# A change to a kernel

A Trainium2 kernel in raw Bass for eight cores. Each change is traced through the code before it is run; then its result is given, and at the end why.

## The inputs

From the reference program:

~~~python
kernel_name = 'mk_prb_d1_jaxref_2048_fada21'
def setup_inputs(seed: int = 0):
    np.random.seed(seed)
    _w = jnp.asarray
    def _L0_attn_setup():
        import jax, jax.numpy as jnp
        import numpy as np
        H = 2048
        I = 4096
        N = 128
        HEADS = 64
        P = 64
        K = 4
        CHUNK = 256
        DT_MIN, DT_MAX = (0.0, 100.0)
        EPS = 1e-05
        def segsum(x):
            T = x.shape[-1]
            cs = jnp.cumsum(x, axis=-1)
            d = cs[..., :, None] - cs[..., None, :]
            mask = jnp.tril(jnp.ones((T, T), dtype=bool))
            return jnp.where(mask, d, -jnp.inf)
        key = jax.random.key(seed)
        ks = jax.random.split(key, 8)
        return {'hidden_states': jax.random.normal(ks[0], (2, 4096, H), jnp.float32), 'in_proj_w': jax.random.normal(ks[1], (2 * (I + N) + HEADS, H), jnp.float32) * 0.02, 'conv_w': jax.random.normal(ks[2], (I + 2 * N, 1, K), jnp.float32) * 0.2, 'conv_b': jax.random.normal(ks[3], (I + 2 * N,), jnp.float32) * 0.02, 'dt_bias': jax.random.uniform(ks[4], (HEADS,), jnp.float32), 'A_log': jnp.log(jax.random.uniform(ks[5], (HEADS,), jnp.float32, 1.0, 16.0)), 'D': jnp.ones((HEADS,), jnp.float32), 'norm_w': jnp.ones((I,), jnp.float32), 'out_proj_w': jax.random.normal(ks[6], (H, I), jnp.float32) * 0.02}
    _L0_attn_in = _L0_attn_setup()
    def _L0_ffn_setup():
        import jax, jax.numpy as jnp
        import numpy as np
        D = 2048
        H_TOTAL = 8192
        E = 8
        K = 2
        HE = H_TOTAL // E
        B, S = (2, 2048)
        key = jax.random.key(seed)
        ks = jax.random.split(key, 8)
        scale_up = 1.0 / np.sqrt(D)
        scale_dn = 1.0 / np.sqrt(HE)
        return {'x': jax.random.normal(ks[0], (B, S, D), dtype=jnp.float32), 'Wg1': jax.random.normal(ks[1], (E, D), dtype=jnp.float32) * 0.02, 'Wg2': jax.random.normal(ks[2], (E, E), dtype=jnp.float32) * 0.2, 'Wup': jax.random.uniform(ks[3], (E, HE, D), dtype=jnp.float32, minval=-scale_up, maxval=scale_up), 'bup': jax.random.uniform(ks[4], (E, HE), dtype=jnp.float32, minval=-scale_up, maxval=scale_up), 'Wdown': jax.random.uniform(ks[5], (E, D, HE), dtype=jnp.float32, minval=-scale_dn, maxval=scale_dn), 'bdown': jax.random.uniform(ks[6], (E, D), dtype=jnp.float32, minval=-scale_dn, maxval=scale_dn)}
    _L0_ffn_in = _L0_ffn_setup()
    _d = {
        "L0_attn_hidden_states": _L0_attn_in["hidden_states"],
        "L0_attn_in_proj_w": _L0_attn_in["in_proj_w"],
        "L0_attn_conv_w": _L0_attn_in["conv_w"],
        "L0_attn_conv_b": _L0_attn_in["conv_b"],
        "L0_attn_dt_bias": _L0_attn_in["dt_bias"],
        "L0_attn_A_log": _L0_attn_in["A_log"],
        "L0_attn_D": _L0_attn_in["D"],
        "L0_attn_norm_w": _L0_attn_in["norm_w"],
        "L0_attn_out_proj_w": _L0_attn_in["out_proj_w"],
        "L0_ffn_Wg1": _L0_ffn_in["Wg1"],
        "L0_ffn_Wg2": _L0_ffn_in["Wg2"],
        "L0_ffn_Wup": _L0_ffn_in["Wup"],
        "L0_ffn_bup": _L0_ffn_in["bup"],
        "L0_ffn_Wdown": _L0_ffn_in["Wdown"],
        "L0_ffn_bdown": _L0_ffn_in["bdown"],
    }
    _x0 = _d["L0_attn_hidden_states"]
    _d["L0_attn_hidden_states"] = jax.random.normal(jax.random.fold_in(jax.random.key(seed), 1), (8, 2048, 2048), dtype=_x0.dtype)
    del _x0
    return _d
~~~

## The kernel

This version passes the check below. Parts that the changes do not touch are left out, as marked.

~~~python
import contextlib
import numpy as np
import concourse.bass as bass
import concourse.mybir as mybir
from concourse.bass_utils import run_bass_kernel_spmd
F32 = mybir.dt.float32
BF16 = mybir.dt.bfloat16
I32 = mybir.dt.int32
AF = mybir.ActivationFunctionType
ALU = mybir.AluOpType
AX = mybir.AxisListType
T = 2048
# ... lines 13 to 19 left out
CH = 128
NCH = T // CH
# ... lines 22 to 29 left out
NBLK = (2 * T + EXP * 127) // 128
# ... lines 31 to 41 left out
class Kernel:
# ... lines 43 to 45 left out
    def sem(self, name):
        return self.stack.enter_context(self.nc.semaphore(name))
# ... lines 48 to 51 left out
    def sb(self, name, shape, dt, scope=None, side=None):
        st = scope if scope is not None else self.stack
        if side is None:
            return st.enter_context(self.nc.sbuf_tensor(name, list(shape), dt))
        return st.enter_context(self.nc.sbuf_tensor(name, list(shape), dt, side=side))
    def build(self):
# ... lines 58 to 77 left out
        self.tril_h = self.din("tril", [128, 128])
        self.bdn_h = self.din("bdn", [EXP, D])
        self.negHE_h = self.din("negHE", [24, 8 * CH])
        self.one3_h = self.din("one3", [3, CH])
# ... lines 82 to 86 left out
        self.csA_h = self.dint("csA", [NCH, 3, NH, CH], BF16)
        self.csB_h = self.dint("csB", [NCH, NH, 3, CH], BF16)
# ... lines 89 to 95 left out
        self.id16 = self.sb("id16", [128, 128], BF16)
        self.tril = self.sb("tril_s", [128, 128], F32)
# ... lines 98 to 109 left out
        self.pall = self.stack.enter_context(nc.psum_tensor("psumAll", [128, 4096], F32))
        self.pb = [self.pall[:, i * 512:(i + 1) * 512] for i in range(8)]
# ... lines 112 to 143 left out
    def scan_inputs(self):
# ... lines 145 to 150 left out
        self.gg = [carve(256, True) for b in range(2)]
        self.w16 = [carve(128) for b in range(2)]
        self.dl = [carve(CH)[0:27] for b in range(4)]
        self.dr = [carve(1024)[0:27] for b in range(3)]
# ... lines 155 to 167 left out
        self.s_x = [self.sem(f"xc_loaded{b}") for b in range(2)]
# ... lines 169 to 175 left out
    def load_cols(self, e, fs):
        b = fs % 2
        e.dma_start(self.ea[b], self.eag_h[0, fs]).then_inc(self.s_cst[b], 16)
        e.dma_start(self.gg[b], self.eag_h[1, fs]).then_inc(self.s_cst[b], 16)
        e.dma_start(self.w16[b], self.w_h[fs]).then_inc(self.s_cst[b], 16)
    def load_dl(self, e, k):
        fs, c = divmod(k, NCH)
        e.dma_start(self.dl[k % 4][0:24, :],
                    self.csB_h[c, fs * 8:fs * 8 + 8].rearrange("h i l -> (h i) l")
                    ).then_inc(self.s_dl[k % 4], 16)
    def load_dr(self, e, k):
        fs, c = divmod(k, NCH)
        e.dma_start(self.dr[k % 3][24:27, :].rearrange("i (h l) -> i h l", h=8),
                    self.csA_h[c, :, fs * 8:fs * 8 + 8, :]).then_inc(self.s_dr[k % 3], 16)
    def load_x(self, e, g):
        fs, cq = divmod(g, 4)
        t0 = (cq % 2) * 512
        e.dma_start(self.xc[g % 2].rearrange("p (j x) -> p j x", j=4),
                    self.xg_h[4 * fs:4 * fs + 4, cq // 2, :, t0:t0 + 512].rearrange(
                        "j p x -> p j x")).then_inc(self.s_x[g % 2], 16)
    def load_z(self, e, k):
        fs, c = divmod(k, NCH)
        e.dma_start(self.z16[k % 3],
                    self.zs_h[c * CH:(c + 1) * CH, fs * 512:(fs + 1) * 512]
# ... lines 200 to 202 left out
        for y, sem, c in ((ya, self.s_ya[b], t), (yb, self.s_yb[b], NTT + t)):
# ... lines 204 to 208 left out
    def phase1(self):
        nc, pb = self.nc, self.pb
        st = contextlib.ExitStack()
# ... lines 212 to 226 left out
        s_x = [self.sem(f"x_loaded{b}") for b in range(3)]
# ... lines 228 to 249 left out
        def sync(e):
            e.dma_start(xt[0][:, :], self.x_h[0:128, :]).then_inc(s_x[0], 16)
            e.dma_start(wg1v, self.wg1_h.rearrange("p (k e) -> p k e", k=KT)).then_inc(s_c, 16)
            e.dma_start(self.idf[:, :], self.idf_h).then_inc(s_c, 16)
            for t in range(1, 3):
                e.dma_start(xt[t][:, :], self.x_h[t * 128:(t + 1) * 128, :]).then_inc(s_x[t], 16)
# ... lines 256 to 261 left out
            for t in range(NTT):
                if t + 3 < NTT:
                    e.wait_ge(s_ap, t + 1)
                    e.dma_start(xt[t % 3][:, :], self.x_h[(t + 3) * 128:(t + 4) * 128, :]
                                ).then_inc(s_x[t % 3], 16)
# ... lines 267 to 277 left out
        def pool(e):
            e.dma_start(self.id16[:, :], self.idf_h).then_inc(s_i16, 16)
# ... lines 280 to 285 left out
        def vector(e):
            def stats(t):
                e.wait_ge(s_x[t % 3], 16 * (t // 3 + 1))
# ... lines 289 to 294 left out
            def nb(t):
                e.wait_ge(s_rs, t + 1)
                e.scalar_tensor_tensor(lnst[:, t * 8 + 4:t * 8 + 5], lnst[:, t * 8:t * 8 + 1],
                                       -1.0, lnst[:, t * 8 + 3:t * 8 + 4],
                                       ALU.mult, ALU.mult).then_inc(s_nb, 1)
# ... lines 300 to 309 left out
            def sub_lo(t):
# ... lines 311 to 314 left out
                e.tensor_tensor(lo[b][:, :], xnf[b][:, :], hi[b][:, :],
                                ALU.subtract).then_inc(s_lo, 1)
# ... lines 317 to 331 left out
            e.tensor_tensor(wsmv[:, :, 72:80], wg1v, wsmv[:, :, 64:72],
                            ALU.subtract).then_inc(s_prep, 1)
# ... lines 334 to 385 left out
        def tensor(e):
            def transposes(t, src, bank, s_in, s_ev, s_out):
                e.wait_ge(s_in, t + 1)
                for j in range(2):
# ... lines 390 to 392 left out
                    for k in range(8):
                        c = 8 * j + k
                        m = e.transpose(pv[:, k * 128:(k + 1) * 128],
                                        src[:, c * 128:(c + 1) * 128], self.id16[:, :])
# ... lines 397 to 441 left out
    def phase2(self):
        nc, pb, pall = self.nc, self.pb, self.pall
        st = contextlib.ExitStack()
# ... lines 445 to 534 left out
        def bc(x, n):
            return x.unsqueeze(2).broadcast_to([128, x.shape[1], n])
        def bm(x, n):
            return x.unsqueeze(1).broadcast_to([128, n, x.shape[1]])
# ... lines 539 to 590 left out
        def conv_bank(n, b2):
            return (0, 2, 5)[conv_set(n)] + b2
        def half_psum(n):
            c0 = conv_bank(n, 0) * 512
            return pall[:, c0:c0 + 1024]
        def sync(e):
# ... lines 597 to 601 left out
            e.dma_start(self.tril[:, :], self.tril_h).then_inc(s_k, 16)
# ... lines 603 to 658 left out
        def pool(e):
# ... lines 660 to 676 left out
            for n in range(1, NHALF):
# ... lines 678 to 690 left out
                if n == 40:
                    e.wait_ge(s_sp, 16 * 24)
                    e.wait_ge(s_gw, 32)
                    for b in range(4):
                        e.dma_start(self.dl[b][24:27, :], self.one3_h).then_inc(self.s_one, 16)
                    for b in range(3):
                        e.dma_start(self.dr[b][0:24, :], self.negHE_h).then_inc(self.s_neg, 16)
# ... lines 698 to 712 left out
        def tensor(e):
            def transposes(n):
# ... lines 715 to 720 left out
                for t in range(8):
                    m = e.transpose(pv[:, t * 128:(t + 1) * 128], src[:, t * 128:(t + 1) * 128],
                                    self.id16[:, :])
# ... lines 724 to 733 left out
            def small(name):
# ... lines 735 to 751 left out
                elif name in ("cs0", "cs1"):
                    e.wait_ge(s_r, r(0, "lm"))
                    m = colsum(self.tril[:, :], int(name[2]))
# ... lines 755 to 766 left out
            def rows_t(n):
# ... lines 768 to 771 left out
                for k in range(8):
                    c = 8 * j + k
                    m = e.transpose(pv[:, k * 128:(k + 1) * 128],
                                    xg[b % 2][:, c * 128:(c + 1) * 128], self.id16[:, :])
                m.then_inc(s_t, 1)
            def hid_t(b):
# ... lines 778 to 780 left out
                for k in range(8):
                    m = e.transpose(pv[:, k * 128:(k + 1) * 128],
                                    h16[b % 2][:, k * 128:(k + 1) * 128], self.id16[:, :])
                m.then_inc(s_h, 1)
            def up(u):
# ... lines 786 to 792 left out
                e.matmul(bank[:, :], self.eqT[:, b:b + 1].broadcast_to([16, 128]),
# ... lines 794 to 804 left out
            for n in range(NHALF):
# ... lines 806 to 810 left out
                for b2 in range(2):
                    t0 = hf * HT + b2 * 512
                    for k in range(KT):
                        m = e.matmul(pb[conv_bank(n, b2)][:, :],
# ... lines 815 to 817 left out
                    if b2 == 0:
# ... lines 819 to 925 left out
        def vector(e):
# ... lines 927 to 929 left out
            def conv(n):
# ... lines 931 to 935 left out
                for kk in (2, 1, 0):
# ... lines 937 to 939 left out
                    if hf == 1:
                        e.wait_ge(s_hl, 4 * j + s)
                        e.scalar_tensor_tensor(
                            cb[:, 0:s], hl[:, 3 - s:3], convw[:, j * 4 + kk:j * 4 + kk + 1],
                            cb[:, 0:s], ALU.mult, ALU.add).then_inc(s_hl, 1)
                    if hf == 1 and kk == 0:
                        e.wait_ge(s_hl, 4 * j + 4)
                    e.scalar_tensor_tensor(
                        cb[:, s:HT], ps[:, 0:HT - s], convw[:, j * 4 + kk:j * 4 + kk + 1],
                        cb[:, s:HT], ALU.mult, ALU.add).then_inc(s_cd, 1)
            def split(name, b):
# ... lines 951 to 956 left out
                e.tensor_tensor(rr[:, 0:512], pb[7][:, :], o[:, 0], ALU.subtract
# ... lines 958 to 961 left out
                e.tensor_tensor(rr[:, 512:1024], rr[:, 0:512], o[:, 1], ALU.subtract
# ... lines 963 to 970 left out
            def top_two():
# ... lines 972 to 978 left out
                e.tensor_tensor(v, ge, cst[:, C_DESC:C_DESC + 128], ALU.mult).then_inc(s_r, 1)
# ... lines 980 to 984 left out
                e.scalar_tensor_tensor(L2, oh1, -1e30, L, ALU.mult, ALU.add).then_inc(s_r, 1)
# ... lines 986 to 990 left out
                e.tensor_tensor(v, ge, cst[:, C_DESC:C_DESC + 128], ALU.mult).then_inc(s_r, 1)
# ... lines 992 to 997 left out
                e.tensor_tensor(dif, m1, m2, ALU.subtract).then_inc(s_r, 1)
            def slot_numbers():
# ... lines 1000 to 1003 left out
                e.tensor_tensor_scan(incl, cst[:, C_KEEP:C_KEEP + 128], totE, 0.0,
                                     ALU.mult, ALU.add).then_inc(s_r, 1)
                w("incl")
                e.tensor_tensor(excl, incl, totE, ALU.subtract).then_inc(s_r, 1)
# ... lines 1008 to 1012 left out
                e.tensor_tensor_scan(binc, cst[:, C_ONE:C_ONE + 8], nb, 0.0,
                                     ALU.mult, ALU.add).then_inc(s_r, 1)
                w("binc")
                e.tensor_tensor(base, binc, nb, ALU.subtract).then_inc(s_r, 1)
                w("base")
                e.scalar_tensor_tensor(et(sbase), bc(base, 16), 128.0, et(excl),
                                       ALU.mult, ALU.add).then_inc(s_r, 1)
# ... lines 1020 to 1024 left out
                e.tensor_tensor(q1, slots, oh1, ALU.mult).then_inc(s_r, 1)
                w("q1")
                e.tensor_reduce(slf[:, 0:16], te(q1), AX.X, ALU.add).then_inc(s_r, 1)
                e.tensor_tensor(q2, slots, oh2, ALU.mult).then_inc(s_r, 1)
# ... lines 1029 to 1032 left out
            def block_keys():
                e.wait_ge(s_ra, ra(0, "th"))
                e.tensor_scalar(self.wts[:, 0:16], th, 0.5, 0.5, ALU.mult, ALU.add
                                ).then_inc(s_r, 1)
                e.tensor_scalar(self.wts[:, 16:32], th, -0.5, 0.5, ALU.mult, ALU.add
                                ).then_inc(s_r, 1)
                w("w2")
                e.tensor_tensor(te(sco), te(oh1), bc(self.wts[:, 0:16], 8), ALU.mult
                                ).then_inc(s_r, 1)
                e.tensor_tensor(te(q1), te(oh2), bc(self.wts[:, 16:32], 8), ALU.mult
# ... lines 1043 to 1047 left out
                e.tensor_tensor(nee, ne8, cst[:, C_EP1:C_EP1 + 8], ALU.mult).then_inc(s_r, 1)
# ... lines 1049 to 1053 left out
                e.tensor_tensor(p3, c3, bm(nee, NBLK), ALU.mult).then_inc(s_r, 1)
# ... lines 1055 to 1057 left out
                e.tensor_scalar(key, eb1, 1.0, None, ALU.subtract).then_inc(s_r, 1)
# ... lines 1059 to 1063 left out
                e.tensor_scalar(nchg, chg, -FAR, FAR, ALU.mult, ALU.add).then_inc(s_r, 1)
                w("nchg")
                e.scalar_tensor_tensor(ix, key, 128.0, nchg, ALU.mult, ALU.add).then_inc(s_r, 1)
# ... lines 1067 to 1069 left out
            def slot_blocks():
                bio = cst[:, C_BIO:C_BIO + NBLK + 1]
                e.tensor_scalar(sdiv, slf, 1.0 / 128, None, ALU.mult).then_inc(s_r, 1)
# ... lines 1073 to 1076 left out
                e.tensor_tensor(oh39, ge40[:, :, 0:NBLK], ge40[:, :, 1:NBLK + 1], ALU.subtract
# ... lines 1078 to 1080 left out
                e.scalar_tensor_tensor(pos, blk1, -128.0, slf, ALU.mult, ALU.add
                                       ).then_inc(s_r, 1)
                e.tensor_scalar(vals[:, :, 0:NBLK], oh39, cst[:, C_PIX:C_PIX + 1], None,
                                ALU.mult).then_inc(s_r, 1)
                for i in range(2):
                    e.tensor_tensor(vals[:, 16 * i:16 * i + 16, NBLK:2 * NBLK],
                                    oh39[:, 16 * i:16 * i + 16, :],
                                    bc(cst[:, C_T16:C_T16 + 16], NBLK), ALU.mult
# ... lines 1089 to 1103 left out
            def expert_bias():
# ... lines 1105 to 1110 left out
                e.scalar_tensor_tensor(self.bup[:, :], buph, cst[0:16, C_LOM:C_LOM + 1], bupf,
                                       ALU.mult, ALU.add).then_inc(s_r, 1)
            def step_sizes():
# ... lines 1114 to 1118 left out
                e.scalar_tensor_tensor(heads(aa), heads(dt), -1.0, bm(eA, NCH),
                                       ALU.mult, ALU.mult).then_inc(s_r, 1)
# ... lines 1121 to 1128 left out
            def gate_u(u):
# ... lines 1130 to 1133 left out
                e.scalar_tensor_tensor(h16[b % 2][:, h * 512:(h + 1) * 512], ut[h], 1.0,
                                       pb[5 + h][:, :], ALU.add, ALU.mult).then_inc(s_uh, 1)
            e.wait_ge(s_k, 128)
            logits_in()
            for n in range(NHALF):
# ... lines 1139 to 1148 left out
                if n == 4:
                    block_keys()
                if n == 5:
                    slot_blocks()
                if n == 6:
                    slot_places()
                    expert_bias()
                if n == small_at["tk"]:
                    slot_tokens()
                    step_sizes()
                if n == small_at["cs0"]:
                    copy_sum("cs0", csS[:, 0:512])
                if n == small_at["cl0"]:
                    copy_sum("cl0", clS[:, 0:512])
                if n == small_at["cs1"]:
                    copy_sum("cs1", csS[:, 512:1024])
                if n == small_at["cl1"]:
                    copy_sum("cl1", clS[:, 512:1024])
                    w("cl1c")
                    e.tensor_tensor(dsx, clS, csS, ALU.subtract).then_inc(s_r, 1)
                if n == 18:
                    e.wait_ge(s_ra, ra(0, "ds"))
                    e.tensor_tensor(by_group(w16s), from_heads(dt), from_heads(dsx), ALU.mult
                                    ).then_inc(s_r, 1)
                    e.tensor_tensor(csm, csS, lnd, ALU.subtract).then_inc(s_r, 1)
                for i, name in enumerate(("A0", "A1", "B0", "B1")):
                    if n == small_at[name]:
                        split(name, i)
        with nc.Block() as block:
            block.tensor(tensor)
            block.vector(vector)
            block.scalar(scalar)
            block.gpsimd(pool)
            block.sync(sync)
        st.close()
    def phase3(self):
        nc, pb, pall = self.nc, self.pb, self.pall
        st = contextlib.ExitStack()
        btok = self.btok
        ea, gg, w16, dl, dr, xc = self.ea, self.gg, self.w16, self.dl, self.dr, self.xc
        hd, z16, zt, y, sq = self.hd, self.z16, self.zt, self.y, self.sq
        s_dl, s_dr, s_x, s_zl, s_hd = self.s_dl, self.s_dr, self.s_x, self.s_zl, self.s_hd
        wz = [self.late, self.sb("wzs1", [128, KT * 512], BF16, st)]
# ... lines 1192 to 1198 stand in the diff
        ygs = [self.sb(f"ygs{b}", [128, 512], BF16, st) for b in range(3)]
        Mt = [self.sb(f"Mt{b}", [128, 1024], BF16, st) for b in range(3)]
        Xd = [self.sb(f"Xd{b}", [128, 512], BF16, st) for b in range(2)]
        yg = [self.sb(f"yg{b}", [128, 512], BF16, st) for b in range(2)]
# ... lines 1203 to 1209 stand in the diff
        s_zt = self.sem("z_tanh")
        s_zs = self.sem("z_gated")
        s_yo = self.sem("yoff_matmul")
        s_st = self.sem("state_matmul")
        s_yd = self.sem("ydiag_matmul")
        s_yt = self.sem("yg_transposed")
        s_e1 = self.sem("yoff_scaled")
        s_xd = self.sem("Xd_done")
        s_df = self.sem("skip_factors")
        s_xD = self.sem("XD_done")
        s_pg = self.sem("state_decayed")
        s_pa = self.sem("state_added")
        s_p16 = self.sem("state_cast")
        s_y = self.sem("y_done")
        s_yg = self.sem("y_gated")
        s_sq = self.sem("y_squared")
        s_nwh = self.sem("nw_halved")
        s_ye = self.sem("ygT_evicted")
        s_ygst = [self.sem(f"ygT_stored{b}") for b in range(3)]
        s_dn = self.sem("down_matmul")
        s_de = self.sem("down_evicted")
        s_ys = [self.sem(f"rows_stored{b}") for b in range(4)]
        NI = 8 * NCH
        NDU = 4 * NBLK
        NZ0 = 2 * NCH
        D0, D1, DQ = 4, 112, 45
        def downs(k):
            if k < D0 or k >= D1:
                return range(0)
            if k < NZ0:
                w = NZ0 - D0
                return range(DQ * (k - D0) // w, DQ * (k - D0 + 1) // w)
            w = D1 - NZ0
            return range(DQ + (NDU - DQ) * (k - NZ0) // w,
                         DQ + (NDU - DQ) * (k - NZ0 + 1) // w)
        def first_downs(k):
            dn = list(downs(k))
            return dn[:(len(dn) + 1) // 2], dn[(len(dn) + 1) // 2:]
        def n_state(k):
            return (k // NCH) * (NCH - 1) + k % NCH
        def n_off(k):
            return (k // NCH) * (NCH - 1) + k % NCH - 1
        def n_decay(k):
            return (k // NCH) * (NCH - 2) + k % NCH - 1
        def hq(x, k):
            fs, c = divmod(k, NCH)
            return x[fs % 2][:, c * 8:c * 8 + 8].unsqueeze(2).broadcast_to([128, 8, PP])
        def hq4(x, k):
            fs, c = divmod(k, NCH)
            return x[fs % 2][:, c * 8:c * 8 + 8].rearrange("p (j h) -> p j h", j=4).unsqueeze(
                3).broadcast_to([128, 4, 2, PP])
        def bth(x):
            return x.rearrange("p (h q) -> p h q", h=8)
        def x_item(k):
            return xc[(k // 4) % 2].rearrange("p (j t c) -> p j t c", j=4, t=4)[:, :, k % 4, :]
        LATE = 7 * NCH + 5
        ring = []
        for k in range(NI):
            d1, d2 = first_downs(k)
            ring += [("d", n) for n in d1 + d2]
            if k >= 1:
                ring.append(("t", k - 1))
        ring.append(("t", NI - 1))
        place = {job: i for i, job in enumerate(ring)}
        def ring_bank(job):
            return pb[6 + place[job] % 2]
        def ring_free(e, job):
            i = place[job]
            if i >= 2:
                kind, n = ring[i - 2]
                if kind == "d":
                    e.wait_ge(s_de, n + 1)
                else:
                    e.wait_ge(s_ye, 4 * (n + 1))
        def sync(e):
            def store_y(k):
                fs, c = divmod(k, NCH)
                e.wait_ge(s_ye, 4 * (k + 1))
                e.dma_start(self.ygt_h[c, :, fs * 512:(fs + 1) * 512], ygs[k % 3][:, :]
                            ).then_inc(s_ygst[k % 3], 16)
            def store_rows(n):
                b, u = divmod(n, 4)
                e.wait_ge(s_de, n + 1)
                e.dma_start(self.ys_h[b * 128:(b + 1) * 128, u * 512:(u + 1) * 512],
                            yst[n % 4][:, :]).then_inc(s_ys[n % 4], 16)
            for b in range(2):
                e.wait_ge(self.s_xst[b], 16 * 32)
            for k in range(NI):
                fs, c = divmod(k, NCH)
                if k % 4 == 0 and k + 4 < NI:
                    if k >= 4:
                        e.wait_ge(s_yd, k)
                    self.load_x(e, k // 4 + 1)
                if c == 4 and fs < 7:
                    if fs >= 1:
                        e.wait_ge(s_y, fs * NCH)
                    self.load_cols(e, fs + 1)
                if k + 2 < NZ0:
                    if k >= 1:
                        e.wait_ge(s_yg, k)
                    self.load_z(e, k + 2)
                for n in downs(k):
                    if n >= 1:
                        store_rows(n - 1)
                    if n % 4 == 0 and n >= 4 and n // 4 + 1 < NBLK:
                        e.wait_ge(s_dn, n)
                        self.load_h(e, n // 4 + 1)
                if k >= 2:
                    store_y(k - 2)
                if k == LATE:
                    e.wait_ge(s_zm, 5 * NCH)
                    for b in range(3):
                        e.wait_ge(s_ygst[b], 16 * len(range(b, 7 * NCH + 1, 3)))
                    e.dma_start(self.ygc0, self.ygt_h[0]).then_inc(self.s_ygc[0], 16)
            store_rows(NDU - 1)
            store_y(NI - 2)
            store_y(NI - 1)
            for b in range(3):
                e.wait_ge(s_ygst[b], 16 * len(range(b, NI, 3)))
            for b in range(4):
                e.wait_ge(s_ys[b], 16 * (NDU // 4))
        def pool(e):
            row = e.alloc_register("last_expert_row3")
# ... lines 1333 to 1343 stand in the diff
                        e.wait_ge(s_dn, n)
                        e.indirect_dma_start(
                            self.w_piece(u), None, self.wdn_h[u],
                            bass.IndirectOffsetOnAxis(self.wi[:, b + 1:b + 2], 0),
                            bounds_check=row, oob_is_err=False).then_inc(self.s_wd[u], 16)
                if k % NCH == 0 and 3 <= k // NCH <= 6:
                    fs = k // NCH + 1
                    e.wait_ge(s_zm, NCH * (fs - 3))
                    e.dma_start(wz[fs % 2][:, :], self.wz_h[fs]).then_inc(self.s_wz[fs % 2], 16)
                if 40 <= k < 112 and k % 3 == 0:
                    n = (k - 40) // 3
                    o, q = divmod(n, 8)
                    cols = slice(q * 2048, (q + 1) * 2048)
                    e.dma_start(self.wob_h[o, :, cols], self.wo_h[1 + o, :, cols]
                                ).then_inc(self.s_wob[o], 16)
                if k == LATE:
                    e.wait_ge(s_zm, 5 * NCH)
                    for b in range(4):
                        e.wait_ge(s_ys[b], 16 * (NDU // 4))
                    self.gather_rows(e, slot, 0, self.ya0, self.yb0)
                if k == D1:
                    e.wait_ge(s_dn, NDU)
                    for h in range(2):
                        e.dma_start(self.wbuf[h][:, :], self.wo_h[0, :, h * 8192:(h + 1) * 8192]
                                    ).then_inc(self.s_wo[0], 16)
        def tensor(e):
            def gram(c):
                if c >= 1:
                    e.wait_ge(s_gm, c)
                e.matmul(pb[0][:, 0:128], self.bct[:, c * CH:(c + 1) * CH],
                         self.bct[:, T + c * CH:T + (c + 1) * CH],
                         start=True, stop=True).then_inc(s_g, 1)
            def decay(k):
                e.wait_ge(s_dl[k % 4], 16 * (k // 4 + 1))
                e.wait_ge(s_dr[k % 3], 16 * (k // 3 + 1))
# ... lines 1379 to 1391 stand in the diff
                n = k - NZ0
                e.wait_ge(self.s_wz[fs % 2], 16 * (fs // 2 + 1))
                if n >= 1:
                    e.wait_ge(s_zs, n)
                for j in range(KT):
                    m = e.matmul(pb[0][:, :], self.xnT[:, j, c * CH:(c + 1) * CH],
                                 wz[fs % 2][:, j * 512:(j + 1) * 512],
                                 start=(j == 0), stop=(j == KT - 1))
                m.then_inc(s_zm, 1)
            def yoff(k):
                c = k % NCH
                i = n_off(k)
                e.wait_ge(s_p16, i + 1)
                if i >= 1:
                    e.wait_ge(s_e1, i)
                e.matmul(pb[3][:, :], self.bct[:, T + c * CH:T + (c + 1) * CH],
                         P16[i % 2][:, :], start=True, stop=True).then_inc(s_yo, 1)
            def state(k):
                c = k % NCH
                i = n_state(k)
                e.wait_ge(s_xd, i + 1)
                if i >= 1:
                    e.wait_ge(s_pa, i)
                e.matmul(pb[4][:, :], btok[:, c * 128:(c + 1) * 128], Xd[i % 2][:, :],
                         start=True, stop=True).then_inc(s_st, 1)
            def ydiag(k):
                e.wait_ge(s_m, k + 1)
                e.wait_ge(s_x[(k // 4) % 2], 16 * (k // 8 + 1))
                e.wait_ge(s_xD, k + 1)
                if k >= 1:
                    e.wait_ge(s_y, k)
                e.matmul(pb[5][:, :], self.id16[:, :], XD[k % 2][:, :], start=True, stop=False)
                x = x_item(k)
                for h in range(8):
                    m = e.matmul(pb[5][:, h * PP:(h + 1) * PP],
                                 Mt[k % 3][:, h * CH:(h + 1) * CH],
                                 x[:, h // 2, (h % 2) * PP:(h % 2 + 1) * PP],
                                 start=False, stop=(h == 7))
                m.then_inc(s_yd, 1)
            def down(n):
                b, u = divmod(n, 4)
                e.wait_ge(self.s_wd[u], 16 * (b + 1))
                if u == 0:
                    e.wait_ge(s_hd[b % 2], 16 * (b // 2 + 1))
                ring_free(e, ("d", n))
                bank = ring_bank(("d", n))
                w = self.w_piece(u)
                for j in range(8):
                    m = e.matmul(bank[:, :], hd[b % 2][:, j * 128:(j + 1) * 128],
                                 w[:, j * 512:(j + 1) * 512], start=(j == 0), stop=(j == 7))
                m.then_inc(s_dn, 1)
            def ygt(k):
                e.wait_ge(s_yg, k + 1)
                ring_free(e, ("t", k))
                pv = ring_bank(("t", k))[:, 0:256].bitcast(BF16)
                for j in range(4):
                    m = e.transpose(pv[:, j * 128:(j + 1) * 128],
                                    yg[k % 2][:, j * 128:(j + 1) * 128], self.id16[:, :])
# ... lines 1450 to 1456 stand in the diff
                c = k % NCH
                d1, d2 = first_downs(k)
                if k + 1 < NI:
                    decay(k + 1)
                if k + 1 < NCH:
                    gram(k + 1)
                if c >= 1:
                    yoff(k)
                if c < NCH - 1:
                    state(k)
                for n in d1:
                    down(n)
                ydiag(k)
                if NZ0 <= k + 1 < NI:
                    zgroup(k + 1)
                for n in d2:
                    down(n)
                if k >= 1:
                    ygt(k - 1)
            ygt(NI - 1)
        def scalar(e):
            def tanh_z(k):
                n = k - NZ0
                e.wait_ge(s_zm, n + 1)
                if n >= 2:
                    e.wait_ge(s_zs, n - 1)
                e.activation(zt[n % 2], pb[0][:, :], AF.Tanh, scale=0.5
                             ).then_inc(s_zt, 1)
            def square(k):
                fs, c = divmod(k, NCH)
                e.wait_ge(s_y, k + 1)
                if k >= 1:
                    e.wait_ge(s_sq, k)
# ... lines 1490 to 1496 stand in the diff
            def cast(k):
                i = n_state(k)
                e.wait_ge(s_pa, i + 1)
                if i >= 2:
                    e.wait_ge(s_yo, i - 1)
                e.activation(P16[i % 2][:, :], P32[:, :], AF.Copy).then_inc(s_p16, 1)
            def evict_down(n):
                e.wait_ge(s_dn, n + 1)
                if n >= 4:
                    e.wait_ge(s_ys[n % 4], 16 * (n // 4))
                e.activation(yst[n % 4][:, :], ring_bank(("d", n))[:, :], AF.Copy, scale=0.5
                             ).then_inc(s_de, 1)
            def evict_ygt(k):
                fs = k // NCH
                e.wait_ge(s_yt, k + 1)
                if k == 0:
                    e.wait_ge(s_nwh, 1)
                if k >= 3:
                    e.wait_ge(s_ygst[k % 3], 16 * (k // 3))
                pv = ring_bank(("t", k))[:, 0:256].bitcast(BF16)
                for j in range(4):
                    e.activation(ygs[k % 3][:, j * 128:(j + 1) * 128],
                                 pv[:, j * 128:(j + 1) * 128], AF.Copy,
                                 scale=self.nwcol[:, fs * 4 + j:fs * 4 + j + 1]
                                 ).then_inc(s_ye, 1)
            dexp(0)
            for k in range(NI):
                d1, d2 = first_downs(k)
                if k == 1:
                    for b in range(2):
                        e.wait_ge(self.s_xst[b], 16 * 32)
                if k >= NZ0:
                    tanh_z(k)
                if k + 1 < NI:
                    dexp(k + 1)
                if k + 3 < NI:
                    self.load_dl(e, k + 3)
                    self.load_dr(e, k + 3)
                if k % NCH < NCH - 1:
                    cast(k)
                for n in d1:
                    evict_down(n)
                square(k)
                for n in d2:
                    evict_down(n)
                if k >= 1:
                    evict_ygt(k - 1)
            evict_ygt(NI - 1)
        def vector(e):
            def skip_factors(fs):
                if fs == 0:
                    e.wait_ge(self.s_dc, 16)
                if fs >= 2:
                    e.wait_ge(s_xD, NCH * (fs - 1))
# ... lines 1551 to 1565 stand in the diff
                                ALU.mult).then_inc(s_gm, 1)
            def mask(k):
                c = k % NCH
                mt = Mt[k % 3][:, :].rearrange("p (h l) -> p h l", h=8)
                e.wait_ge(s_ex, k + 1)
                e.wait_ge(s_gm, min(k, NCH - 1) + 1)
                e.tensor_tensor(mt, mt, Gm[:, c * CH:(c + 1) * CH].unsqueeze(1)
                                .broadcast_to([128, 8, CH]), ALU.mult).then_inc(s_m, 1)
            def xdec(k):
                i = n_state(k)
                e.wait_ge(s_x[(k // 4) % 2], 16 * (k // 8 + 1))
                e.wait_ge(self.s_cst[(k // NCH) % 2], 48 * (k // (2 * NCH) + 1))
                if i >= 2:
                    e.wait_ge(s_st, i - 1)
                e.tensor_tensor(Xd[i % 2][:, :].rearrange("p (j h q) -> p j h q", j=4, h=2),
                                x_item(k).rearrange("p j (h q) -> p j h q", h=2),
                                hq4(w16, k), ALU.mult).then_inc(s_xd, 1)
            def gate_z(k):
                n = k - NZ0
                e.wait_ge(s_zt, n + 1)
                e.wait_ge(s_yg, k - 2)
                e.scalar_tensor_tensor(z16[k % 3], zt[n % 2], 1.0, pb[0][:, :],
                                       ALU.add, ALU.mult).then_inc(s_zs, 1)
            def scale_off(k):
                i = n_off(k)
                e.wait_ge(s_yo, i + 1)
                if k >= 2:
                    e.wait_ge(s_sq, k - 1)
# ... lines 1594 to 1603 stand in the diff
                if k % NCH >= 1:
                    e.wait_ge(s_pg, n_decay(k) + 1)
                    e.tensor_tensor(P32[:, :], P32[:, :], pb[4][:, :], ALU.add
                                    ).then_inc(s_pa, 1)
                else:
                    if i >= 1:
                        e.wait_ge(s_p16, i)
                    e.tensor_copy(P32[:, :], pb[4][:, :]).then_inc(s_pa, 1)
            def add_y(k):
                yb = y[k % 2]
                e.wait_ge(s_yd, k + 1)
                if k % NCH >= 1:
                    e.wait_ge(s_e1, n_off(k) + 1)
                    e.tensor_tensor(yb, yb, pb[5][:, :], ALU.add).then_inc(s_y, 1)
                else:
                    if k >= 2:
                        e.wait_ge(s_sq, k - 1)
                        e.wait_ge(s_yg, k - 1)
                    e.tensor_copy(yb, pb[5][:, :]).then_inc(s_y, 1)
            def gate_y(k):
                e.wait_ge(s_y, k + 1)
                if k >= NZ0:
                    e.wait_ge(s_zs, k - NZ0 + 1)
                else:
                    e.wait_ge(s_zl[k % 3], 16 * (k // 3 + 1))
                if k >= 2:
# ... lines 1630 to 1651 stand in the diff
                    gram_mask(k + 1)
                if c < NCH - 1:
                    add_state(k)
                if k + 1 < NI and (k + 1) % NCH < NCH - 1:
                    xdec(k + 1)
                add_y(k)
# ... lines 1658 to 1665 stand in the diff
            block.tensor(tensor)
            block.vector(vector)
            block.scalar(scalar)
            block.gpsimd(pool)
            block.sync(sync)
        st.close()
    def phase4(self):
        nc, pb = self.nc, self.pb
        st = contextlib.ExitStack()
        wo = [None] + [self.sb(f"wo{s}", [128, 32 * 512], BF16, st) for s in range(1, 4)]
        ygc = [self.ygc0, self.sb("ygc1", [128, I4], BF16, st)[:, :], self.bct[:, :]]
        acc = [self.sb(f"acc{b}", [128, D], F32, st) for b in range(3)]
        ya = [self.ya0, self.sb("ya1", [128, D], BF16, st)[:, :]]
        yb = [self.yb0, self.sb("yb1", [128, D], BF16, st)[:, :]]
        scoT = self.btok[0:EXP, :]
        bdn16 = self.sb("bdn16", [EXP, D], BF16, st)
        rst = self.sb("rst", [128, NTT], F32, st)
        s_sc = self.sem("scoT_loaded")
        s_bd = self.sem("bdn_loaded")
        s_rs = self.sem("rms_sum")
        s_ra = self.sem("rms_act")
        s_yg, s_ya, s_yb = self.s_ygc, self.s_ya, self.s_yb
        s_x = [self.sem(f"xres_loaded{b}") for b in range(3)]
        s_bm = self.sem("bias_matmul")
        s_be = self.sem("bias_added")
        s_ad = self.sem("rows_added")
        s_om = self.sem("out_matmul")
        s_of = self.sem("out_final")
        s_ost = [self.sem(f"out_stored{b}") for b in range(3)]
        order = [(t, s) for s in range(4) for t in range(3)]
        order += [(t, s) for t in range(3, NTT) for s in range(4)]
        def wo_block(s, j):
            if s == 0:
                return self.wbuf[j // 16][:, (j % 16) * 512:(j % 16 + 1) * 512]
            return wo[s][:, j * 512:(j + 1) * 512]
        place = {ts: n for n, ts in enumerate(order)}
        def sync(e):
            def load(t):
                e.wait_ge(s_om, place[(t - 3, 3)] + 1)
                e.dma_start(ygc[t % 3], self.ygt_h[t]).then_inc(s_yg[t % 3], 16)
                e.wait_ge(s_ost[t % 3], 16 * (t // 3))
                e.dma_start(acc[t % 3][:, :], self.x_h[t * 128:(t + 1) * 128, :]
                            ).then_inc(s_x[t % 3], 16)
            e.dma_start(ygc[1], self.ygt_h[1]).then_inc(s_yg[1], 16)
            e.dma_start(scoT.rearrange("e (t c) -> e t c", t=NTT),
                        self.scoh_h.rearrange("(t e) c -> e t c", t=NTT)).then_inc(s_sc, 16)
            e.dma_start(acc[0][:, :], self.x_h[0:128, :]).then_inc(s_x[0], 16)
            e.dma_start(ygc[2], self.ygt_h[2]).then_inc(s_yg[2], 16)
            for t in range(1, 3):
                e.dma_start(acc[t][:, :], self.x_h[t * 128:(t + 1) * 128, :]
                            ).then_inc(s_x[t], 16)
# ... lines 1717 to 1743 left out
        def vector(e):
            def prep(t):
                b = t % 2
                ab = acc[t % 3]
                e.wait_ge(s_x[t % 3], 16 * (t // 3 + 1))
# ... lines 1749 to 1755 left out
                e.scalar_tensor_tensor(ab[:, :], ya[b], self.wts[:, t:t + 1], ab[:, :],
                                       ALU.mult, ALU.add).then_inc(s_ad, 1)
                e.wait_ge(s_yb[b], 16 * (t // 2 + 1))
                e.wait_ge(s_ad, 2 * t + 1)
                e.scalar_tensor_tensor(ab[:, :], yb[b], self.wts[:, NTT + t:NTT + t + 1],
                                       ab[:, :], ALU.mult, ALU.add).then_inc(s_ad, 1)
            def final(n):
# ... lines 1763 to 1766 left out
                e.scalar_tensor_tensor(acc[t % 3][:, sl], pb[n % 4][:, :], rst[:, t:t + 1],
                                       acc[t % 3][:, sl], ALU.mult, ALU.add).then_inc(s_of, 1)
# ... lines 1769 to 1818 left out
def shared_weights(inputs):
# ... lines 1820 to 1863 left out
    w["one3"] = np.ones((3, CH), f32)
    w["idf"] = np.eye(128, dtype=f32)
    w["tril"] = np.triu(np.ones((128, 128), f32))
# ... lines 1867 to 1887 left out
~~~

## The check

Each version is built for the chip and then run in the instruction-level simulator with its race detector on. The run must end, and the outputs must be finite and agree with the reference within bounds. A version can fail by a data race, a semaphore race, a deadlock, NaN or inf, wrong values, a read of memory that it has not written, or a refusal by the build. The simulator fills memory that was never written with NaN and refuses most reads of bytes that still belong to an earlier tile. The race detector takes semaphore waits and drains, with what follows from them, as order. Queue order serves between TensorE's matmuls and transposes, except in the row-tile case below; on another engine it does not order a compute instruction's write after an earlier compute instruction's read, whatever the distance. It also counts as data races, when nothing orders them, two engines on one PSUM bank and 32-partition quadrant, reads included; two matmuls from different row tiles of one tiling mode into one bank and quadrant; and two Pool instructions in which different Q7 cores both read or both write the same 16 partitions, the cores being counted from each operand's start partition. A wait on an engine's compute instruction covers its earlier compute instructions. Most reads of SBUF or PSUM bytes last written under another tensor's name are refused, padding included.

## Change 1, to the kernel above

~~~diff
--- before.py
+++ after.py
@@ -1192,7 +1192,6 @@
         dfx = [self.sb(f"dfx{b}", [128, 512], BF16, st) for b in range(2)]
         P32 = self.sb("P32", [128, 512], F32, st)
         P16 = [self.sb(f"P16_{b}", [128, 512], BF16, st) for b in range(2)]
-        neg = self.sb("neg", [128, CH], BF16, st)
         Gm = self.sb("Gm", [128, NCH * CH], BF16, st)
         XD = [self.sb(f"XD{b}", [128, 512], BF16, st) for b in range(2)]
         yst = [self.sb(f"yst{b}", [128, 512], BF16, st) for b in range(4)]
@@ -1203,7 +1202,7 @@
         s_g = self.sem("g_matmul")
         s_gm = self.sem("g_masked")
         s_dm = self.sem("decay_matmul")
-        s_ng = self.sem("neg_mask")
+        s_cl = self.sem("decay_clamped")
         s_ex = self.sem("decay_exp")
         s_m = self.sem("decay_masked")
         s_zm = self.sem("z_matmul")
@@ -1333,11 +1332,29 @@
             e.reg_mov(row, EXP * 128 - 1)
             slot = e.alloc_register("last_slot3")
             e.reg_mov(slot, NBLK * 128 - 1)
+            def skip_x(k):
+                fs = k // NCH
+                e.wait_ge(s_x[(k // 4) % 2], 16 * (k // 8 + 1))
+                e.wait_ge(s_df, fs + 1)
+                if k >= 2:
+                    e.wait_ge(s_yd, k - 1)
+                e.tensor_tensor(XD[k % 2][:, :].rearrange("p (j c) -> p j c", j=4), x_item(k),
+                                dfx[fs % 2][:, :].rearrange("p (j c) -> p j c", j=4), ALU.mult
+                                ).then_inc(s_xD, 1)
+            def decay_state(k):
+                e.wait_ge(s_p16, n_state(k))
+                e.tensor_tensor(bth(P32[:, :]), bth(P32[:, :]), hq(gg, k), ALU.mult
+                                ).then_inc(s_pg, 1)
             for b in range(2):
                 e.wait_ge(self.s_xst[b], 16 * 32)
             for fs in (2, 3):
                 e.dma_start(wz[fs % 2][:, :], self.wz_h[fs]).then_inc(self.s_wz[fs % 2], 16)
+            skip_x(0)
             for k in range(NI):
+                if 1 <= k % NCH < NCH - 1:
+                    decay_state(k)
+                if k + 1 < NI:
+                    skip_x(k + 1)
                 for n in downs(k):
                     b, u = divmod(n - 1, 4)
                     if n >= 1 and b + 1 < NBLK:
@@ -1379,13 +1396,8 @@
                 if k >= 1:
                     e.wait_ge(s_ex, k)
                 for b2 in range(2):
-                    e.matmul(pb[1 + b2][:, :], dl[k % 4][:, :],
-                             dr[k % 3][:, b2 * 512:(b2 + 1) * 512], start=True, stop=False)
-                for b2 in range(2):
-                    m = e.matmul(pb[1 + b2][:, :].rearrange("p (h l) -> p h l", h=4),
-                                 self.id16[:, :],
-                                 neg[:, :].unsqueeze(1).broadcast_to([128, 4, CH]),
-                                 start=False, stop=True)
+                    m = e.matmul(pb[1 + b2][:, :], dl[k % 4][:, :],
+                                 dr[k % 3][:, b2 * 512:(b2 + 1) * 512], start=True, stop=True)
                 m.then_inc(s_dm, 1)
             def zgroup(k):
                 fs, c = divmod(k, NCH)
@@ -1450,7 +1462,6 @@
                 m.then_inc(s_yt, 1)
             e.wait_ge(self.s_one, 64)
             e.wait_ge(self.s_neg, 48)
-            e.wait_ge(s_ng, 1)
             gram(0)
             decay(0)
             for k in range(NI):
@@ -1490,7 +1501,7 @@
                 e.activation(sq, y[k % 2], AF.Square,
                              accum_out=self.ss[:, c * 8 + fs:c * 8 + fs + 1]).then_inc(s_sq, 1)
             def dexp(k):
-                e.wait_ge(s_dm, k + 1)
+                e.wait_ge(s_cl, k + 1)
                 if k >= 3:
                     e.wait_ge(s_yd, k - 2)
                 e.activation(Mt[k % 3][:, :], pall[:, 512:1536], AF.Exp).then_inc(s_ex, 1)
@@ -1551,15 +1562,10 @@
                 e.tensor_copy(bth(dfx[fs % 2][:, :]),
                               self.dcol[:, fs * 8:fs * 8 + 8].unsqueeze(2).broadcast_to(
                                   [128, 8, PP])).then_inc(s_df, 1)
-            def skip_x(k):
-                fs = k // NCH
-                e.wait_ge(s_x[(k // 4) % 2], 16 * (k // 8 + 1))
-                e.wait_ge(s_df, fs + 1)
-                if k >= 2:
-                    e.wait_ge(s_yd, k - 1)
-                e.tensor_tensor(XD[k % 2][:, :].rearrange("p (j c) -> p j c", j=4), x_item(k),
-                                dfx[fs % 2][:, :].rearrange("p (j c) -> p j c", j=4), ALU.mult
-                                ).then_inc(s_xD, 1)
+            def clamp(k):
+                e.wait_ge(s_dm, k + 1)
+                e.tensor_scalar(pall[:, 512:1536], pall[:, 512:1536], 4.7, None, ALU.min
+                                ).then_inc(s_cl, 1)
             def gram_mask(c):
                 e.wait_ge(s_g, c + 1)
                 e.tensor_tensor(Gm[:, c * CH:(c + 1) * CH], pb[0][:, 0:128], self.tril[:, :],
@@ -1594,10 +1600,6 @@
                     e.wait_ge(s_yg, k - 1)
                 e.tensor_tensor(bth(y[k % 2]), bth(pb[3][:, :]), hq(ea, k), ALU.mult
                                 ).then_inc(s_e1, 1)
-            def decay_state(k):
-                e.wait_ge(s_p16, n_state(k))
-                e.tensor_tensor(bth(P32[:, :]), bth(P32[:, :]), hq(gg, k), ALU.mult
-                                ).then_inc(s_pg, 1)
             def add_state(k):
                 i = n_state(k)
                 e.wait_ge(s_st, i + 1)
@@ -1630,22 +1632,20 @@
                     e.wait_ge(s_yt, k - 1)
                 e.tensor_tensor(yg[k % 2][:, :], y[k % 2], z16[k % 3], ALU.mult
                                 ).then_inc(s_yg, 1)
-            e.tensor_scalar(neg[:, :], self.tril[:, :], 1.0, 1e30, ALU.subtract, ALU.mult
-                            ).then_inc(s_ng, 1)
+            clamp(0)
             gram_mask(0)
             xdec(0)
             skip_factors(0)
-            skip_x(0)
             mask(0)
             e.wait_ge(self.s_nw, 16)
             e.tensor_scalar(self.nwcol[:, 8:32], self.nwcol[:, 8:32], 0.5, None, ALU.mult
                             ).then_inc(s_nwh, 1)
             for k in range(NI):
                 c = k % NCH
+                if k + 1 < NI:
+                    clamp(k + 1)
                 if k >= NZ0:
                     gate_z(k)
-                if 1 <= c < NCH - 1:
-                    decay_state(k)
                 if c >= 1:
                     scale_off(k)
                 if k + 1 < NCH:
@@ -1658,8 +1658,6 @@
                 gate_y(k)
                 if c == NCH - 2 and k + 2 < NI:
                     skip_factors(k // NCH + 1)
-                if k + 1 < NI:
-                    skip_x(k + 1)
                 if k + 1 < NI:
                     mask(k + 1)
         with nc.Block() as block:
~~~

### Trace

1. The hunks in order.
 - The `neg` buffer is dropped.
 - `s_ng` becomes `s_cl`.
 - `skip_x` and `decay_state` become Pool code. `skip_x(0)` stands before the Pool loop. Inside it, `decay_state(k)` (c from 1 to 14) and `skip_x(k + 1)` stand ahead of the Pool DMAs of trip k.
 - `decay` loses its mask matmuls, so one matmul per bank 1 and 2 has start and stop.
 - The tensor's `s_ng` wait goes.
 - `dexp` waits on `s_cl` instead of `s_dm`.
 - The vector gets `clamp`, an in-place min with 4.7 on `pall[:, 512:1536]`, and loses the two moved functions and the `neg` preparation.

2. `clamp` operand legality. It is a VectorE `tensor_scalar` with one PSUM tensor input and an fp32 PSUM output of 1024 columns over banks 1 and 2. A single PSUM input and a 4-byte write are both within the Trainium skill's PSUM rules. The Pool operands are `XD`, `xc`, `dfx`, `P32` and `gg`, all SBUF, so the PSUM ban on GpSimd is not touched.

3. Order around banks 1 and 2. `decay(k)` waits `s_ex >= k`, so exp of k-1 has read before the matmuls write. `clamp(k)` waits `s_dm >= k + 1`, and the increment sits on the second matmul, which completes after the first. `dexp(k)` waits `s_cl >= k + 1`. The chain PE, DVE, ACT, PE is closed for k = 0, 1 and 127.

4. Is the clamp numerically adequate without the mask? Masked entries could be large positive; after the min they give at most exp(4.7), about 110. `mask` then multiplies by `Gm`, which `gram_mask` multiplied by `tril`, zero there. Allowed entries carry ln dt, and with dt capped at 100 that is at most 4.605, below 4.7. No inf and no distortion appear.

5. `decay_state` on Pool, P32 order. It waits `s_p16 >= n_state(k)`. For k = 1 that is 1: `cast(0)` has read P32, and `cast(0)` waited for `add_state(0)`. `add_state(k)` on the vector waits `s_pg >= n_decay(k) + 1`, for k = 1 the value 1. At a new fs, `tensor_copy` to P32 waits `s_p16 >= i`, behind the last decay through `add_state` and its cast. Both directions hold.

6. Does Pool read `gg` before its load? `decay_state` names no `s_cst`. The chain is `s_p16` from `cast`, `s_pa` from `add_state`, `s_st` from `state`, `s_xd` from `xdec`, and `xdec` waits `s_cst` for 48 per fs, all three loads. Since c is at least 1, trip k-1 belongs to the same fs. Overwriting is covered too: `load_cols` waits `s_y >= fs * NCH`, past every `add_state` of the older fs and so past its decays.

7. `skip_x` on Pool. It waits `s_x`, `s_df >= fs + 1` and, from k = 2, `s_yd >= k - 1`, so the earlier `XD` slot was consumed. `skip_factors` for fs 2 and up waits `s_xD >= NCH * (fs - 1)`, before rewriting a `dfx` buffer. `ydiag(k)` waits `s_xD >= k + 1`. No unordered pair appears.

8. The early clamp cycle. The vector starts with `clamp(0)`, which needs `decay(0)`, issued by the tensor before its loop. In trip k the tensor issues `decay(k + 1)` first, needing `dexp(k)`, which the scalar issued in trip k-1 (or before the loop). The vector's `clamp(k + 1)` at the head of trip k needs only that, and `dexp(k + 1)` follows. It progresses.

9. Pool now does compute that the tensor waits on, so every blocking wait in its queue matters. First, the `downs` waits: trip k waits `s_dn >= n`, that is `down(n - 1)`, which the tensor issues in trip k or earlier. The tensor then needs at most `skip_x(k)` and `decay_state(k)`, both issued by Pool ahead of these waits. A middle trip such as k = 48 also waits `s_zm >= 16`: `zgroup(47)` is issued in tensor trip 46. The trip k = 96 waits 64: `zgroup(95)` in trip 94. These clear.

10. The trip `k == D1` = 112 waits `s_dn >= NDU`; all downs fall in trips below 112, so it clears.

11. The trip k = `LATE` = 7 * 16 + 5 = 117. `s_zm >= 80` is met by `zgroup(111)`. Then comes `for b in range(4): e.wait_ge(s_ys[b], 16 * (NDU // 4))`. `NBLK` is (4096 + 8 * 127) // 128 = 39, so `NDU` = 156 and each of the four semaphores must reach 16 * 39 = 624. Which store supplies the last 16 of `s_ys[3]`? Its stores are n = 3, 7, ..., 155, exactly 39 of them, so n = 155 is required.

12. Where is `store_rows(155)` issued? In the sync loop, `downs(k)` triggers `store_rows(n - 1)`, so the last inside is 154, at k = 111. `store_rows(NDU - 1)` stands after the whole sync loop. Pool in trip 117 therefore waits until sync leaves its loop.

13. Can sync leave it? Pool before this wait issued `skip_x(118)`, so `s_xD` reaches 119. `skip_x(119)` is in Pool trip 118, behind the blocked wait. The tensor's `ydiag(118)` runs with `s_xD >= 119`, but `ydiag(119)` needs 120 and stops, leaving `s_yd` at 119. Sync at k = 120 has `k % 4 == 0 and k + 4 < NI` (124 < 128), so it executes `e.wait_ge(s_yd, k)` with 120. That is never met.

14. Does another path break the cycle? `s_ys` is raised only in `store_rows`, on sync. `s_xD` is raised only in Pool's `skip_x`. `decay_state(118)` is stuck behind the same wait. Before the change Pool had nothing that trips 118 to 127 needed, since `skip_x` and `decay_state` ran on the vector; this wait could then last until the end of phase 3. The cycle is now Pool waits sync, sync waits tensor, tensor waits Pool.

15. Weighing. Steps 2 to 8 show the moved accesses ordered and the clamp sound. The cycle of steps 11 to 14 depends only on queue order and fixed counts, so every schedule meets it, at Pool trip 117. The forecast is a deadlock late in phase 3: `s_ys[3]` stays at 608 while 624 is awaited.

Verdict before the run: it deadlocks (chance of passing: 3 in 100).

### Result

The version deadlocked.

~~~text
DeadlockException: Deadlock detected!
simulate(): machine quiescent with 5 timeline(s) still parked — deadlock:
  Core 0: ACT waits for DVE, DVE waits for PL, PL waits for SP, SP waits for ACT.
  Core 0: ACT is stuck at I-24531 (EventSemaphore, just before kernel.py:1513): state_added (Sem224) is 111 and must be >= 112. DVE I-21592 (TensorTensor, kernel.py:1608) would add 1, but comes 1 instruction after I-21591, where DVE is stuck; 8 more instructions would add to it.
  Core 0: DVE is stuck at I-21591 (EventSemaphore, just before kernel.py:1608): state_decayed (Sem223) is 103 and must be >= 104. PL I-25752 (TensorTensor, kernel.py:1346) would add 1, but comes 4 instructions after I-25748, where PL is stuck; 8 more instructions would add to it.
  Core 0: PL is stuck at I-25748 (EventSemaphore, just before kernel.py:204): rows_stored3 (Sem239) is 608 and must be >= 624. SP I-26598 (DMACopy, kernel.py:1292) would add 16, but comes 21 instructions after I-26577, where SP is stuck.
  Core 0: SP is stuck at I-26577 (EventSemaphore, just before kernel.py:1287): ygT_evicted (Sem230) is 468 and must be >= 472. ACT I-24539 (Activation, kernel.py:1529) would add 1, but comes 8 instructions after I-24531, where ACT is stuck; 43 more instructions would add to it.
  Core 0: PE is stuck at I-18224 (EventSemaphore, just before kernel.py:1419): state_cast (Sem225) is 111 and must be >= 112. ACT I-24533 (Activation, kernel.py:1513) would add 1, but comes 2 instructions after I-24531, where ACT is stuck; 8 more instructions would add to it.
~~~

## Trying a fix

Steps 11 to 14 found it: Pool at `LATE` sees `rows_stored3` 608, not 624. Step 14's stuck `decay_state(118)` closes the cycle first: DVE has `state_decayed` 103 of 104, so SP's `store_y(117)` sees 468 of 472. Row store 155 must precede such waits.

~~~diff
--- before.py
+++ after.py
@@ -1314,4 +1314,6 @@
                         e.wait_ge(s_dn, n)
                         self.load_h(e, n // 4 + 1)
+                if k == D1:
+                    store_rows(NDU - 1)
                 if k >= 2:
                     store_y(k - 2)
@@ -1321,5 +1323,4 @@
                         e.wait_ge(s_ygst[b], 16 * len(range(b, 7 * NCH + 1, 3)))
                     e.dma_start(self.ygc0, self.ygt_h[0]).then_inc(self.s_ygc[0], 16)
-            store_rows(NDU - 1)
             store_y(NI - 2)
             store_y(NI - 1)
~~~

The last store moves to sync trip 112. It needs `s_de >= 156`, supplied by `evict_down(155)` in scalar trip 111, while Pool has issued compute through `skip_x(118)` before it blocks. All four `s_ys` totals stay 624, each store is still issued once, and no memory is added. The remaining risk is a race or wrong value in the moved Pool code that the deadlock hid; the waits in the printed code order those accesses, so passing is likely. Chance of passing: 90 in 100.

The patched version passed the check.

The run confirms that the two edits remove the deadlock and that no race or wrong value lay behind it in the simulator; the patched version was not run on a chip. The patch cures the fault. Pool keeps its new work, and all four totals stay. Sync now waits for `s_de` 156 before `store_y(110)`. Moving the `LATE` gather and its waits behind the Pool loop would be another place to mend (not run).

## Why change 1 failed

The rule comes from the code and the message: an engine's queue stops at an unmet wait, and nothing behind it issues. Before the change the vector issued `decay_state` and `skip_x`, so Pool could sit at its `s_ys` wait until sync had finished its loop. The wait for the last row store became unsafe only with work behind it that sync needs. The cycle lies in the program's own waits, so a chip would hang too (not run).

The trace in hindsight. The forecast of the trace was right, and steps 11, 12 and 14 decided it: Pool at `LATE`, `store_rows(155)` after sync's loop, and `decay_state(118)` behind the wait.

Step 13 is false in where engines stop. "`ydiag(119)` needs 120 and stops": TensorE stops earlier, at `yoff(119)`, on `s_p16`. "Sync at k = 120": sync never gets there; it is parked in trip 119, in `store_y(117)`. The try's cause credits "Steps 11 to 14" as a whole, although it places sync rightly itself.

Step 14's last sentence is false as well: Pool waits for sync, sync for the scalar engine, the scalar engine for the vector engine and the vector engine for Pool. TensorE is stopped by this cycle but is no link of it.

Step 4's ln dt bound rests partly on left-out lines. The patched version's pass speaks for steps 2 to 8 in the simulator.

To carry over. When work moves onto another engine's queue, take each wait in that queue ahead of moved work, find the instruction that supplies the last count it needs, and check that this instruction does not depend, directly or through other engines, on work now queued behind the wait.
